# A change to a kernel

A Trainium2 kernel in raw Bass. Each change is traced through the code before it is run; then its result is given, and at the end why.

## The inputs

The reference program's inputs, by name, type and shape:

~~~text
x: float32 [8, 128, 512]
itok_B_0_7: int32 [8]
itok_B_2_6: int32 [8]
itok_B_0_23: int32 [8]
itok_Bx16_0_63: int32 [8, 16]
itok_B_207_1644: int32 [8]
L0_cond_W: float32 [512, 512]
L0_cond_Wr: float32 [8, 512]
L0_cond_A: float32 [8, 16, 512]
L0_cond_B: float32 [8, 512, 16]
L1_cond_W_gate: float32 [1376, 512]
L1_cond_W_up: float32 [1376, 512]
L1_cond_W_down: float32 [512, 1376]
L1_cond_A_gate: float32 [1, 16, 16, 512]
L1_cond_B_gate: float32 [1, 16, 1376, 16]
L1_cond_A_up: float32 [1, 16, 16, 512]
L1_cond_B_up: float32 [1, 16, 1376, 16]
L1_cond_A_down: float32 [1, 16, 16, 1376]
L1_cond_B_down: float32 [1, 16, 512, 16]
L2_cond_W: float32 [512, 512]
L2_cond_b: float32 [512]
L2_cond_lora_As: float32 [32, 512, 16]
L2_cond_lora_Bs: float32 [32, 16, 512]
L3_cond_Wq: float32 [4096, 512]
L3_cond_Wk: float32 [1024, 512]
L3_cond_Wv: float32 [1024, 512]
L3_cond_Wo: float32 [512, 4096]
L3_cond_q_norm_w: float32 [128]
L3_cond_k_norm_w: float32 [128]
L3_cond_k_cache: float32 [64, 32, 8, 128]
L3_cond_v_cache: float32 [64, 32, 8, 128]
~~~

## The kernel

This version passes the check below. Parts that the changes do not touch are left out, as marked.

~~~python
import concourse.bass as bass
from concourse import mybir
from contextlib import ExitStack
import numpy as np
P = 128
NB, T, D = 8, 128, 512
NT = NB * T
C = D // P
HALF = 512
E, R = 8, 16
F = 1376
FC = (F + P - 1) // P
FR = F - (FC - 1) * P
FG = F // R
HQ, HK, DH = 32, 8, 128
REP = HQ // HK
PAGES, PSIZE, NPP = 64, 32, 16
L = NPP * PSIZE
KC = L // P
KEYS = L + T
NGP = HK // 2
UNITS = 2 * NB
EPS = 1e-6
SCALE = 1.0 / float(np.sqrt(DH))
NEG = -1e30
TWO_PI = 2.0 * np.pi
ROUND = 1.5 * 2.0 ** 23
# ... lines 28 to 30 left out
K_ID, K_BM, K_IO, K_E, K_FR, K_P, K_END = 0, 128, 136, 648, 656, 720, 721
# ... lines 32 to 41 left out
ALU = mybir.AluOpType
ACT = mybir.ActivationFunctionType
AX = mybir.AxisListType
def build(nc, a, out):
    with ExitStack() as ctx:
        def sb(name, shape, dt=fp32):
            return ctx.enter_context(nc.sbuf_tensor(name, shape, dt))
# ... lines 49 to 53 left out
        x_scratch = nc.dram_tensor("x_scratch", (NB, P, 2, C, T), fp32, kind="Internal").ap()
        tab_scratch = nc.dram_tensor("tab_scratch", (NB, P, 4, DH), fp32, kind="Internal").ap()
        banks = ctx.enter_context(nc.psum_tensor("banks", [P, 8, 512], fp32))
        with ExitStack() as early:
            def early_sb(name, shape):
                return early.enter_context(nc.sbuf_tensor(name, shape, fp32))
# ... lines 60 to 65 left out
def layers012(nc, a, const, xT_b, acc, ints, q_w, k_w, banks):
    ident = const[:, K_ID:K_BM]
    blockmask = const[:, K_BM:K_IO]
    def bank(n):
        return banks[:, n, :]
    with ExitStack() as part1:
        ctx = part1
        def sb(name, shape, dt=fp32, stack=ctx):
            return stack.enter_context(nc.sbuf_tensor(name, shape, dt))
        def sem(name):
            return ctx.enter_context(nc.semaphore(name))
        xT_a = acc[:, :, :].rearrange("p b d -> p (b d)").rearrange("p (c t) -> p c t", c=C)
        RAW = 8
# ... lines 79 to 130 left out
        def rows(src, n, m=P):
            return src[n * P:n * P + m, :]
        def blockwise(dst, n, m=P):
            return dst[:, :, n * P:n * P + m]
        groups = []
# ... lines 136 to 154 left out
        def fr(n):
            return P if n < FC - 1 else FR
# ... lines 157 to 209 left out
        AD_TAIL = [g for g, (k, n) in enumerate(groups) if k == "ad" and 4 * n + 4 > FC - 1][0]
        GATHERED = 16 * (6 * NB + 2 * NB)
        block = ctx.enter_context(nc.Block())
        @block.sync
        def _(sp):
            sp.dma_start(const[:, :], a["shape_constants"]).then_inc(consts_in, 16)
            for k, g in sorted(ring_groups.items()):
                if k >= RAW:
                    prev = ring_groups[k - RAW]
                    sp.wait_ge(tr_filled[prev % 2], prev // 2 + 1)
                dst, src = load_of(g)
                sp.dma_start(dst, src).then_inc(raw_in[k % RAW], 16)
        @block.gpsimd
        def _(pool):
            for n, name in enumerate(("itok_B_0_7", "itok_B_207_1644")):
                pool.dma_start(ints[:, n, :], a[name].rearrange("(o b) -> o b", o=1).to_broadcast([P, NB])).then_inc(small_in, 16)
            pool.dma_start(q_w[:, :], a["L3_cond_q_norm_w"].rearrange("(o b) -> o b", o=1).to_broadcast([P, DH])).then_inc(small_in, 16)
            pool.dma_start(k_w[:, :], a["L3_cond_k_norm_w"].rearrange("(o b) -> o b", o=1).to_broadcast([P, DH])).then_inc(small_in, 16)
            pool.dma_start(bias2[:, :], a["L2_cond_b"].rearrange("(c p) -> p c", p=P), allow_slow_non_contiguous=True).then_inc(small_in, 16)
            idx = a["itok_B_2_6"].rearrange("(o b) -> o b", o=1)
            for b in range(NB):
                k = pool.value_load(idx[0:1, b:b + 1], min_val=0, max_val=15)
                rb = slice(R * b, R * b + R)
                def row(name):
                    return a[name][0][bass.ds(k, 1)].rearrange("o r d -> (o r) d")
                pool.dma_start(ag_raw[rb, :], row("L1_cond_A_gate")).then_inc(gath_in, 16)
                pool.dma_start(au_raw[rb, :], row("L1_cond_A_up")).then_inc(gath_in, 16)
                pool.dma_start(ad_raw[rb, :], row("L1_cond_A_down")).then_inc(gath_in, 16)
                pool.dma_start(bg_raw[0:FG, b, :, :], row("L1_cond_B_gate").rearrange("(g s) r -> g s r", s=R)).then_inc(gath_in, 16)
                pool.dma_start(bu_raw[0:FG, b, :, :], row("L1_cond_B_up").rearrange("(g s) r -> g s r", s=R)).then_inc(gath_in, 16)
                pool.dma_start(bd_raw[:, b, :, :], row("L1_cond_B_down").rearrange("(g s) r -> g s r", s=4)).then_inc(gath_in, 16)
            g0 = groups.index(("b0", 0))
            pool.wait_ge(raw_in[ring[g0] % RAW], 16 * (ring[g0] // RAW + 1))
            pool.tensor_copy(b0_sorted, raw[:, ring[g0] % RAW, :, :].rearrange("p c t -> p (c t)")
                             .rearrange("p (b s r) -> p s b r", b=NB, s=4)).then_inc(b0_in_order, 1)
            idx2 = a["itok_B_0_23"].rearrange("(o b) -> o b", o=1)
            for b in range(NB):
                k = pool.value_load(idx2[0:1, b:b + 1], min_val=0, max_val=31)
                pool.dma_start(a2T[:, :, R * b:R * b + R], a["L2_cond_lora_As"][bass.ds(k, 1)].rearrange("o (c p) r -> p (o c) r", p=P)).then_inc(gath_in, 16)
                pool.dma_start(b2R[R * b:R * b + R, :], a["L2_cond_lora_Bs"][bass.ds(k, 1)].rearrange("o r d -> (o r) d")).then_inc(gath_in, 16)
            pool.wait_ge(gath_in, GATHERED)
            pool.tensor_copy(bd_sorted, bd_raw.rearrange("p b s r -> p s b r"))
            pool.tensor_copy(bg_sorted[0:FG], bg_raw[0:FG].rearrange("p b s r -> p s b r"))
            pool.tensor_copy(bu_sorted[0:FG], bu_raw[0:FG].rearrange("p b s r -> p s b r")).then_inc(b_in_order, 1)
        @block.tensor
        def _(pe):
# ... lines 256 to 273 left out
            def all_copied(g):
                pe.wait_ge(tr_evac[0], (g + 1) // 2)
                pe.wait_ge(tr_evac[1], g // 2)
            def linear(wT, blocks, lhs_rank, x_of, rank_of, half):
                for n in range(C):
# ... lines 279 to 282 left out
                    for c, m in enumerate(blocks):
                        pe.matmul(dst, wT[0:m, c, n * P:(n + 1) * P], x_of(c, m, half), start=(c == 0), stop=False)
                    pe.matmul(dst, lhs_rank[:, n * P:(n + 1) * P], rank_of(half), start=False, stop=True).then_inc(lin_filled, 1)
                    done["lin"] += 1
            def rank_products(pairs, x, half):
# ... lines 288 to 340 left out
            for half in range(2):
# ... lines 342 to 344 left out
                linear(w2T, [P] * C, b2R, lambda c, m, h: xT_a[:, c, h * HALF:(h + 1) * HALF],
                       lambda h: rank_act[:, 0, h * HALF:(h + 1) * HALF], half)
        def copy_out(eng, g):
            _, dst, src = transposes_of(g)
            eng.wait_ge(tr_filled[g % 2], g // 2 + 1)
            f = nc.scalar.copy if g % 2 == 0 else nc.vector.tensor_copy
            if g == AD_TAIL:
# ... lines 352 to 355 left out
        @block.scalar
        def _(act):
            for g in range(0, END0, 2):
                copy_out(act, g)
            act.wait_ge(router_d, 1)
            nc.scalar.activation(rt[:, 0, :, 1], rt[:, 0, :, 0], ACT.Exp).then_inc(router_exp, 1)
            act.wait_ge(gateT_filled, 1)
            nc.scalar.mul(xT_b[:, 0, 0:HALF], bank(5), 2.0)
            nc.scalar.mul(xT_b[:, 0, HALF:], bank(6), 2.0).then_inc(gateT_evac, 1)
            for g in range(END0 + END0 % 2, END1, 2):
                copy_out(act, g)
            for n in range(2 * FC):
                m = fr(n % FC)
                act.wait_ge(gu_filled, n + 1)
                if n >= 2:
                    act.wait_ge(gu_evac, n - 1)
                nc.scalar.activation(silu[0:m, n % 2, :], bank(2 + 2 * (n % 2))[0:m, :], ACT.Silu).then_inc(silu_done, 1)
        @block.vector
        def _(dve):
            steps = [0]
            def link(ins):
                steps[0] += 1
                ins.then_inc(dve_step, 1)
                dve.wait_ge(dve_step, steps[0])
# ... lines 380 to 384 left out
            def per_tile(col):
                return col.to_broadcast([P, NB, E])
# ... lines 387 to 396 left out
            link(nc.vector.tensor_copy(rt[:, 5, :, 0:2], topi[:, :, 0:2]))
            nc.vector.tensor_tensor(rt[:, 0, :, 0], top[:, :, 1], top[:, :, 0], ALU.subtract).then_inc(router_d, 1)
            dve.wait_ge(router_exp, 1)
            link(nc.vector.tensor_scalar(rt[:, 0, :, 2], rt[:, 0, :, 1], 1.0, None, ALU.add))
# ... lines 401 to 414 left out
            def block_of(x, k):
                return x[:, k % C, (k // C % 2) * HALF:(k // C % 2 + 1) * HALF]
            def residual(k, dst, src):
                dve.wait_ge(lin_filled, k + 1)
                nc.vector.tensor_tensor(block_of(dst, k), bank(6 + k % 2), block_of(src, k), ALU.add).then_inc(lin_evac, 1)
# ... lines 420 to 443 left out
            for half in range(2):
                n_rank += 1
                own_rows([bank(2)], half, 2.0, n_rank)
                for k in range((4 + half) * C, (5 + half) * C):
                    dve.wait_ge(lin_filled, k + 1)
                    nc.vector.scalar_tensor_tensor(block_of(xT_b, k), bank(6 + k % 2), bias2[:, k % C:k % C + 1], block_of(xT_a, k),
                                                   ALU.add, ALU.add).then_inc(lin_evac, 1)
def place_of_weights(n, wqT, wkvT, woT):
    if n < 8:
        return wqT[:, :, :, n * P:(n + 1) * P]
    if n < 12:
        j, k = (n - 8) % 2, (n - 8) // 2
        return wkvT[:, :, :, j, k * DH:(k + 1) * DH]
    return woT[:, :, (n % 2) * REP:(n % 2 + 1) * REP, (n - 12) // 2 * P:((n - 12) // 2 + 1) * P]
def attention_setup(nc, const, xT, ints, q_w, k_w, banks, acc, lens, ident_r, x_scratch, tab_scratch):
    ident = const[:, K_ID:K_BM]
    def bank(n):
        return banks[:, n, :]
    with ExitStack() as ctx:
        def sb(name, shape, dt=fp32):
            return ctx.enter_context(nc.sbuf_tensor(name, shape, dt))
        def sem(name):
            return ctx.enter_context(nc.semaphore(name))
# ... lines 467 to 475 left out
        @block.sync
        def _(sp):
            sp.wait_ge(split_ready, 1)
            for b in range(NB):
                sp.dma_start(x_scratch[b], xs[:, :, :, b * T:(b + 1) * T].bitcast(fp32)).then_inc(stored, 16)
            sp.wait_ge(tabs_ready, 2)
            sp.dma_start(tab_scratch.rearrange("b p k d -> p b k d"), tabs[:, :, :, :]).then_inc(stored, 16)
            sp.wait_ge(stored, 16 * (NB + 1))
        @block.tensor
        def _(pe):
            for t in range(NB):
                for c in range(C):
                    last = pe.transpose(bank(t)[:, c * P:(c + 1) * P], xT[:, c, t * T:(t + 1) * T], ident)
                last.then_inc(x_filled, 1)
        @block.scalar
        def _(act):
            nc.scalar.copy(xs[:, 0, :, :], xT[:, :, :]).then_inc(hi_ready, 1)
            act.wait_ge(ang_ready, 1)
            nc.scalar.activation(ang[:, 0:2, :], ang[:, 0:2, :], ACT.Sin).then_inc(sin_ready, 1)
            for t in range(NB):
                act.wait_ge(x_filled, t + 1)
                nc.scalar.copy(acc[:, t, :], bank(t)).then_inc(x_evac, 1)
        @block.vector
        def _(dve):
            n = [0]
            def link(ins):
                n[0] += 1
                ins.then_inc(step, 1)
                dve.wait_ge(step, n[0])
            nc.vector.tensor_copy(ident_r[:, :], ident)
            link(nc.vector.tensor_copy(lens[:, :], ints[:, 1, :]))
            pos = ang[:, 3, 0:NB]
            link(nc.vector.tensor_scalar(pos, lens[:, :], const[:, K_P:K_P + 1], None, ALU.add))
            f = ang[:, 2, :].rearrange("p (b i) -> p b i", b=NB)
            link(nc.vector.tensor_tensor(f, pos.rearrange("p (b o) -> p b o", o=1).to_broadcast([P, NB, DH // 2]),
                                         const[:, K_FR:K_P].rearrange("p (o i) -> p o i", o=1).to_broadcast([P, NB, DH // 2]), ALU.mult))
            for k, shift in ((0, 0.0), (1, 0.25)):
                turns, r = ang[:, 3, :], ang[:, k, :]
                link(nc.vector.tensor_scalar(turns, ang[:, 2, :], 1.0 / TWO_PI, shift, ALU.mult, ALU.add))
                link(nc.vector.tensor_scalar(turns, turns, ROUND, None, ALU.add))
                link(nc.vector.tensor_scalar(turns, turns, -ROUND, None, ALU.add))
                link(nc.vector.scalar_tensor_tensor(r, turns, -C1, ang[:, 2, :], ALU.mult, ALU.add))
                link(nc.vector.scalar_tensor_tensor(r, turns, -C2, r, ALU.mult, ALU.add))
                link(nc.vector.scalar_tensor_tensor(r, turns, -C3, r, ALU.mult, ALU.add))
                link(nc.vector.tensor_scalar(r, r, TWO_PI * shift, None, ALU.add))
                last = nc.vector.tensor_scalar(r, r, 3.1415925, -3.1415925, ALU.min, ALU.max)
                if k == 0:
                    link(last)
            last.then_inc(ang_ready, 1)
            dve.wait_ge(hi_ready, 1)
            nc.vector.tensor_tensor(xs[:, 1, :, :], xT[:, :, :], xs[:, 0, :, :].bitcast(fp32), ALU.subtract).then_inc(split_ready, 1)
            dve.wait_ge(sin_ready, 1)
            h = DH // 2
            def rows_of(x, lo):
                return x[:, lo:lo + h].rearrange("p (o i) -> p o i", o=1).to_broadcast([P, NB, h])
            sin, cos = (ang[:, k, :].rearrange("p (b i) -> p b i", b=NB) for k in range(2))
            for k, w in enumerate((q_w, k_w)):
                nc.vector.tensor_tensor(tabs[:, :, k, 0:h], cos, rows_of(w, 0), ALU.mult)
                nc.vector.tensor_tensor(tabs[:, :, k, h:DH], cos, rows_of(w, h), ALU.mult)
                nc.vector.scalar_tensor_tensor(tabs[:, :, 2 + k, 0:h], sin, -1.0, rows_of(w, h), ALU.mult, ALU.mult)
                nc.vector.tensor_tensor(tabs[:, :, 2 + k, h:DH], sin, rows_of(w, 0), ALU.mult).then_inc(tabs_ready, 1)
def attention(nc, a, out, const, banks, acc, lens, ident_r, x_scratch, tab_scratch):
    ident = const[:, K_ID:K_BM]
    key_index = const[:, K_IO:K_E]
    def bank(n):
        return banks[:, n, :]
    QP, OUT, SNEW = bank(0), bank(2), bank(5)
    flat01 = banks[:, 0:2, :].rearrange("p n c -> p (n c)")
    QK5 = flat01[:, 0:5 * DH].rearrange("p (h d) -> p h d", h=5)
    KV = bank(1)[:, 0:2 * DH]
    VN = bank(1)[:, DH:2 * DH]
    KTN = bank(1)[:, 2 * DH:2 * DH + T]
    KTC, QT = bank(3), bank(4)
    PT = (bank(6), bank(7))
    with ExitStack() as ctx:
        def sb(name, shape, dt=fp32):
            return ctx.enter_context(nc.sbuf_tensor(name, shape, dt))
        RING = 4
        pages = sb("pages", [1, NB * NPP], i32)
        w_raw = sb("w_raw", [P, RING, D])
        wqT = sb("wqT", [P, 2, C, 2 * REP * DH], fp32r)
        wkvT = sb("wkvT", [P, 2, C, 2, 2 * DH], fp32r)
        woT = sb("woT", [P, 2, 2 * REP, D], fp32r)
        xb = sb("xb", [P, 2, C, T], fp32r)
        tab = sb("tab", [P, 4, DH])
        len_b = sb("len_b", [P, 1])
        k_raw = sb("k_raw", [P, KC, 2, DH])
        v_raw = sb("v_raw", [P, KC, 2, DH])
        mask = sb("mask", [P, L])
        unused = sb("unused", [P, REP])
# ... lines 566 to 573 left out
        v_new = [sb(f"v_new{s}", [P, DH]) for s in range(2)]
        v = [sb(f"v{s}", [P, 2, KC + 1, DH], fp32r) for s in range(2)]
        probs = [sb(f"probs{s}", [P, REP, KEYS]) for s in range(2)]
        stat = sb("stat", [P, 3, REP])
# ... lines 578 to 580 left out
        count = {}
        def sem(name, n=0):
            s = ctx.enter_context(nc.semaphore(name))
            if n:
                count[s.name] = n
            return s
        pages_in, w_in = sem("pages_in"), [sem(f"w_in{n}") for n in range(4)]
        wt_filled, wt_hi, wt_lo = sem("wt_filled"), sem("wt_hi"), sem("wt_lo")
        row_in, tab_in, len_in, k_in, v_in = sem("row_in"), sem("tab_in"), sem("len_in"), sem("k_in"), sem("v_in")
        mask_ready, power_set = sem("mask_ready"), sem("power_set")
        out_stored = sem("out_stored")
        proj_filled = sem("proj_filled", 1)
        squared = sem("squared", 1)
# ... lines 594 to 599 left out
        ktc_filled, ktc_hi, ktc_evac = sem("ktc_filled", 1), sem("ktc_hi", 1), sem("ktc_evac", 1)
        qt_filled, qt_hi, qt_evac = sem("qt_filled", 1), sem("qt_hi", 1), sem("qt_evac", 1)
        snew_filled = sem("snew_filled", 1)
        s_filled = sem("s_filled", REP)
# ... lines 604 to 607 left out
        scaled = sem("scaled", REP)
        pt_filled = sem("pt_filled", KC + 1)
        p_hi_evac, p_lo_evac = sem("p_hi_evac", KC + 1), sem("p_lo_evac", KC + 1)
        pv_done = sem("pv_done", KC + 1)
        o_hi, o_ready = sem("o_hi", 1), sem("o_ready", 1)
        out_filled, out_evac = sem("out_filled", 1), sem("out_evac", 1)
        def wait(eng, s, u, n=None):
            k = count[s.name]
            eng.wait_ge(s, (u + 2) * k + (k if n is None else n))
        def before_first(eng, sems):
            for s in sems:
                eng.sem_inc(s, 2 * count[s.name])
        def row_count(u, n):
            return (u + 2) * (n // 2)
        def loops(eng, prepare, front, unit, tail):
            with eng.Fori(0, NGP) as g:
                prepare(g)
                u0 = g * UNITS
                front(u0, 0)
                unit(u0, 0, 0, False, False, True)
                unit(u0 + 1, 1, 0, True, False, True)
                with eng.Fori(0, NB - 2) as row:
                    b = row + 1
                    u = u0 + 2 * b
                    unit(u, 0, b, True, True, True)
                    unit(u + 1, 1, b, True, True, True)
                u = u0 + 2 * (NB - 1)
                unit(u, 0, NB - 1, True, True, True)
                unit(u + 1, 1, NB - 1, True, True, False)
                tail(u + 1, 1, NB - 1)
        def pt_slot_free(eng, u, c):
            if c < 2:
                wait(eng, pv_done, u - 1)
            else:
                wait(eng, pv_done, u, c - 1)
        def flat(x):
            return x.rearrange("p h t -> p (h t)")
        block = ctx.enter_context(nc.Block())
        @block.sync
        def _(sp):
            sp.dma_start(pages[:, :], a["itok_Bx16_0_63"].rearrange("(o b) n -> o (b n)", o=1)).then_inc(pages_in, 16)
            sp.wait_ge(pages_in, 16)
            wq = a["L3_cond_Wq"].rearrange("(g n p) d -> g n p d", g=NGP, p=P)
            wk = a["L3_cond_Wk"].rearrange("(g n p) d -> g n p d", g=NGP, p=P)
            wv = a["L3_cond_Wv"].rearrange("(g n p) d -> g n p d", g=NGP, p=P)
            wo = a["L3_cond_Wo"].rearrange("(o p) (g j k) -> g o j p k", p=P, g=NGP, j=2)
            cache = {"k": a["L3_cond_k_cache"], "v": a["L3_cond_v_cache"]}
            def load_weights(g, n):
                if n < 8:
                    src = wq[bass.ds(g, 1), n]
                elif n < 12:
                    src = (wk if n < 10 else wv)[bass.ds(g, 1), n % 2]
                else:
                    src = wo[bass.ds(g, 1), (n - 12) // 2, n % 2]
                sp.wait_ge(wt_filled, g * 20 + n + 1)
                sp.dma_start(w_raw[:, n % RING, :], src.rearrange("o p d -> (o p) d")).then_inc(w_in[n % RING], 16)
            def gather(dst, kind, g, page, s):
                for n in range(NPP):
                    sp.dma_start(dst[PSIZE * (n % 4):PSIZE * (n % 4 + 1), n // 4, :, :],
                                 cache[kind][bass.ds(page[n], 1), :, bass.ds(2 * g, 2), :].rearrange("o s h d -> (o s) h d")).then_inc(s, 16)
            def load_front(g, b):
                u = g * UNITS + 2 * b
                wait(sp, proj_filled, u - 1)
                sp.dma_start(xb[:, :, :, :].bitcast(fp32), x_scratch[bass.ds(b, 1)].rearrange("o p k c t -> (o p) k c t")).then_inc(row_in, 16)
                page = [sp.value_load(pages[0:1, bass.ds(b * NPP + n, 1)], min_val=0, max_val=PAGES - 1) for n in range(NPP)]
                wait(sp, crossed, u - 1)
                sp.dma_start(tab[:, :, :], tab_scratch[bass.ds(b, 1)].rearrange("o p k d -> (o p) k d")).then_inc(tab_in, 16)
                wait(sp, ktc_filled, u - 1)
                gather(k_raw, "k", g, page, k_in)
                sp.wait_ge(mask_ready, (u + 2) // 2)
                sp.dma_start(len_b[:, :], lens[:, bass.ds(b, 1)]).then_inc(len_in, 16)
                return page
            def load_values(g, b, page):
                wait(sp, v_ready, g * UNITS + 2 * b - 1)
                gather(v_raw, "v", g, page, v_in)
            with sp.Fori(0, NGP) as g:
                for n in range(RING):
                    load_weights(g, n)
                page = load_front(g, 0)
                for n in range(RING, 20):
                    load_weights(g, n)
                load_values(g, 0, page)
                with sp.Fori(0, NB - 1) as row:
                    load_values(g, row + 1, load_front(g, row + 1))
            wait(sp, out_evac, NGP * UNITS - 1)
            sp.dma_start(out.rearrange("b t d -> t b d"), acc[:, :, :]).then_inc(out_stored, 16)
            sp.wait_ge(out_stored, 16)
        @block.tensor
        def _(pe):
            before_first(pe, [proj_filled, ktc_filled, qt_filled, snew_filled, s_filled, pt_filled, pv_done, out_filled])
            pe.sem_inc(wt_filled, RING)
            def product(dst, w, x, start, stop):
                pe.matmul(dst, w[0], x[0], start=start, stop=False)
                pe.matmul(dst, w[0], x[1], start=False, stop=False)
                return pe.matmul(dst, w[1], x[0], start=False, stop=stop)
            def halves(x, *at):
                return x[(slice(None), 0) + at], x[(slice(None), 1) + at]
            def prepare(g):
                for n in range(20):
                    pe.wait_ge(w_in[n % RING], (g * 5 + n // RING + 1) * 16)
                    if n >= 2:
                        pe.wait_ge(wt_lo, g * 20 + n - 1)
                    for c in range(C):
                        last = pe.transpose(bank(6 + n % 2)[:, c * P:(c + 1) * P], w_raw[:, n % RING, c * P:(c + 1) * P], ident)
                    last.then_inc(wt_filled, 1)
                pe.wait_ge(wt_lo, (g + 1) * 20)
            def project_q(u, j):
                if j == 0:
                    pe.wait_ge(row_in, row_count(u, 16))
                wait(pe, qn_ready, u - 1)
                for c in range(C):
                    product(QP, halves(xb, c), halves(wqT, c, slice(j * REP * DH, (j + 1) * REP * DH)), c == 0, c == C - 1)
            def project_kv(u, j):
                wait(pe, qt_evac, u - 1)
                for c in range(C):
                    last = product(KV, halves(xb, c), halves(wkvT, c, j), c == 0, c == C - 1)
                last.then_inc(proj_filled, 1)
            def cached_keys(u, j):
                if j == 0:
                    pe.wait_ge(k_in, row_count(u, 16 * NPP))
                wait(pe, masked, u - 1, 3)
                for c in range(KC):
                    last = pe.transpose(KTC[:, c * P:(c + 1) * P], k_raw[:, c, j, :], ident)
                last.then_inc(ktc_filled, 1)
            def queries(u):
                wait(pe, rotated, u)
                wait(pe, masked, u - 1, 4)
                for h in range(REP):
                    pe.transpose(QT[:, h * T:(h + 1) * T], qr[:, h, :], ident)
                pe.transpose(KTN, qr[:, REP, :], ident).then_inc(qt_filled, 1)
            def new_scores(u, s):
                wait(pe, qt_evac, u)
                wait(pe, exp_done, u - 1)
                for h in range(REP):
                    last = product(SNEW[:, h * T:(h + 1) * T], halves(qT[s], h), halves(kT[s], slice(L, KEYS)), True, True)
                last.then_inc(snew_filled, 1)
            def scores(u, s, h):
                wait(pe, ktc_evac, u)
                if h >= 2:
                    wait(pe, masked, u, h - 1)
                product(bank(3 + h % 2), halves(qT[s], h), halves(kT[s], slice(0, L)), True, True).then_inc(s_filled, 1)
            def turn_probs(u, j, c):
                if c == 0:
                    wait(pe, scaled, u)
                if c >= 2:
                    wait(pe, p_lo_evac, u, c - 1)
                for h in range(REP):
                    last = pe.transpose(PT[c % 2][:, h * T:(h + 1) * T], probs[j][:, h, c * P:(c + 1) * P], ident)
                last.then_inc(pt_filled, 1)
            def values(u, j, c):
                if c == 0:
                    wait(pe, v_ready, u)
                    wait(pe, out_evac, u - 1)
                wait(pe, p_lo_evac, u, c + 1)
                product(OUT, halves(v[j], c), halves(pT[c % 2]), c == 0, c == KC).then_inc(pv_done, 1)
            def project_out(u, j):
                wait(pe, o_ready, u)
                for h in range(REP):
                    last = product(OUT, halves(oT, slice(h * T, (h + 1) * T)), halves(woT, j * REP + h), h == 0, h == REP - 1)
                last.then_inc(out_filled, 1)
            def front(u, j):
                project_q(u, j)
                project_kv(u, j)
                cached_keys(u, j)
                queries(u)
            def finish(u, j):
                values(u, j, KC)
                project_out(u, j)
            def tail(u, j, b):
                finish(u - 1, 1 - j)
                for c in range(KC + 1):
                    turn_probs(u, j, c)
                    if c >= 1:
                        values(u, j, c - 1)
                finish(u, j)
            def unit(u, j, b, attend_last, finish_last, follow):
                if follow:
                    project_q(u + 1, 1 - j)
                if finish_last:
                    values(u - 2, j, KC)
                if follow:
                    project_kv(u + 1, 1 - j)
                if attend_last:
                    turn_probs(u - 1, 1 - j, 0)
                new_scores(u, j)
                scores(u, j, 0)
                scores(u, j, 1)
                if finish_last:
                    project_out(u - 2, j)
                for c in range(1, KC + 1):
                    if attend_last:
                        turn_probs(u - 1, 1 - j, c)
                    if c < 3:
                        scores(u, j, 1 + c)
                    if attend_last:
                        values(u - 1, 1 - j, c - 1)
                    if c == 2 and follow:
                        cached_keys(u + 1, 1 - j)
                    if c == 3 and follow:
                        queries(u + 1)
            loops(pe, prepare, front, unit, tail)
        @block.scalar
        def _(act):
            before_first(act, [squared, v_hi, ktc_hi, qt_hi, exp_done, p_hi_evac, o_hi])
            def prepare(g):
                for n in range(20):
                    act.wait_ge(wt_filled, g * 20 + n + 1 + RING)
                    nc.scalar.copy(place_of_weights(n, wqT, wkvT, woT)[:, 0], bank(6 + n % 2).rearrange("p (c t) -> p c t", c=C)).then_inc(wt_hi, 1)
            def squares(u, j):
                wait(act, proj_filled, u)
                wait(act, v_ready, u - 2)
                nc.scalar.copy(v_new[j][:, :], VN)
                wait(act, rotated, u - 1)
                nc.scalar.activation(sq[:, :, :], QK5, ACT.Square).then_inc(squared, 1)
            def cached_keys(u, j):
                wait(act, ktc_filled, u)
                wait(act, s_filled, u - 2)
                nc.scalar.copy(kT[j][:, 0, 0:L], KTC).then_inc(ktc_hi, 1)
            def queries(u, j):
                wait(act, qt_filled, u)
                nc.scalar.copy(kT[j][:, 0, L:KEYS], KTN)
                nc.scalar.copy(flat(qT[j][:, 0, :, :]), QT).then_inc(qt_hi, 1)
            def split_values(u, j):
                if j == 0:
                    act.wait_ge(v_in, row_count(u, 16 * NPP))
                wait(act, pv_done, u - 2)
                wait(act, v_ready, u - 2)
                nc.scalar.copy(v[j][:, 0, 0:KC, :], v_raw[:, :, j, :])
                nc.scalar.copy(v[j][:, 0, KC, :], v_new[j][:, :]).then_inc(v_hi, 1)
            def exps(u, h, s):
                wait(act, masked, u, h + 1)
                nc.scalar.activation(probs[s][:, h, 0:L], probs[s][:, h, 0:L], ACT.Exp, bias=stat[:, 2, h:h + 1], scale=-1.0,
                                     accum_out=sums[:, 0, h:h + 1])
                nc.scalar.activation(probs[s][:, h, L:KEYS], SNEW[:, h * T:(h + 1) * T], ACT.Exp, bias=stat[:, 2, h:h + 1], scale=SCALE,
                                     accum_out=sums[:, 1, h:h + 1]).then_inc(exp_done, 1)
            def probs_out(u, c):
                wait(act, pt_filled, u, c + 1)
                pt_slot_free(act, u, c)
                nc.scalar.copy(pT[c % 2][:, 0, :], PT[c % 2]).then_inc(p_hi_evac, 1)
            def output(u):
                wait(act, pv_done, u)
                wait(act, out_filled, u - 1)
                nc.scalar.copy(oT[:, 0, :], OUT).then_inc(o_hi, 1)
            def front(u, j):
                squares(u, j)
                cached_keys(u, j)
                queries(u, j)
            def tail(u, j, b):
                output(u - 1)
                for c in range(KC + 1):
                    probs_out(u, c)
                output(u)
            def unit(u, j, b, attend_last, finish_last, follow):
                if finish_last:
                    output(u - 2)
                if follow:
                    squares(u + 1, 1 - j)
                if attend_last:
                    probs_out(u - 1, 0)
                exps(u, 0, j)
                for c in range(1, KC + 1):
                    if attend_last:
                        probs_out(u - 1, c)
                    if c < REP:
                        exps(u, c, j)
                    if c == 2 and follow:
                        cached_keys(u + 1, 1 - j)
                    if c == 3 and follow:
                        queries(u + 1, 1 - j)
                split_values(u, j)
            loops(act, prepare, front, unit, tail)
        @block.gpsimd
        def _(pool):
            before_first(pool, [inv_rms, crossed, rotated, v_ready])
            pool.memset(half_power[:, :], -0.5).then_inc(power_set, 1)
            pool.wait_ge(power_set, 1)
            def front(u, j):
                if j == 0:
                    pool.wait_ge(tab_in, row_count(u, 16))
                wait(pool, ms_ready, u)
                wait(pool, qn_ready, u - 1)
                nc.gpsimd.tensor_tensor(ss[:, 2, :], ss[:, 1, :], half_power[:, :], ALU.pow).then_inc(inv_rms, 1)
                wait(pool, qn_ready, u)
                wait(pool, qt_filled, u - 1)
                h = DH // 2
                nc.gpsimd.tensor_tensor(qr[:, 0:REP, :], qn[:, 0:REP, :], tab[:, 0:1, :].to_broadcast([P, REP, DH]), ALU.mult)
                nc.gpsimd.tensor_tensor(qr[:, REP, :], qn[:, REP, :], tab[:, 1, :], ALU.mult)
                for lo, of in ((0, h), (h, 0)):
                    nc.gpsimd.tensor_tensor(rope_b[:, 0:REP, lo:lo + h], qn[:, 0:REP, of:of + h], tab[:, 2:3, lo:lo + h].to_broadcast([P, REP, h]), ALU.mult)
                    last = nc.gpsimd.tensor_tensor(rope_b[:, REP, lo:lo + h], qn[:, REP, of:of + h], tab[:, 3, lo:lo + h], ALU.mult)
                last.then_inc(crossed, 1)
                wait(pool, crossed, u)
                nc.gpsimd.tensor_tensor(qr[:, :, :], qr[:, :, :], rope_b[:, :, :], ALU.add).then_inc(rotated, 1)
            def split_values(u, j):
                wait(pool, v_hi, u)
                nc.gpsimd.tensor_tensor(v[j][:, 1, 0:KC, :], v_raw[:, :, j, :], v[j][:, 0, 0:KC, :].bitcast(fp32), ALU.subtract)
                nc.gpsimd.tensor_tensor(v[j][:, 1, KC, :], v_new[j][:, :], v[j][:, 0, KC, :].bitcast(fp32), ALU.subtract).then_inc(v_ready, 1)
            def nothing(*_):
                pass
            def unit(u, j, b, attend_last, finish_last, follow):
                if follow:
                    front(u + 1, 1 - j)
                split_values(u, j)
            loops(pool, nothing, front, unit, nothing)
        @block.vector
        def _(dve):
            dve.sem_inc(mask_ready, 1)
            before_first(dve, [summed, ms_ready, qn_ready, ktc_evac, newmax, masked, total, inverse,
                               scaled, p_lo_evac, qt_evac, o_ready, out_evac])
            def prepare(g):
                for n in range(20):
                    dve.wait_ge(wt_hi, g * 20 + n + 1)
                    w = place_of_weights(n, wqT, wkvT, woT)
                    nc.vector.tensor_tensor(w[:, 1], bank(6 + n % 2).rearrange("p (c t) -> p c t", c=C), w[:, 0].bitcast(fp32), ALU.subtract).then_inc(wt_lo, 1)
            def mean_squares(u):
                wait(dve, squared, u)
                nc.vector.tensor_reduce(ss[:, 0, :], sq[:, :, :], AX.X, ALU.add).then_inc(summed, 1)
                wait(dve, summed, u)
                wait(dve, inv_rms, u - 1)
                nc.vector.tensor_scalar(ss[:, 1, :], ss[:, 0, :], 1.0 / DH, EPS, ALU.mult, ALU.add).then_inc(ms_ready, 1)
            def normed(u):
                wait(dve, inv_rms, u)
                wait(dve, rotated, u - 1)
                nc.vector.tensor_tensor(qn[:, :, :], QK5, ss[:, 2, :].rearrange("p (h o) -> p h o", o=1).to_broadcast([P, 5, DH]), ALU.mult).then_inc(qn_ready, 1)
            def row_mask(u):
                dve.wait_ge(len_in, row_count(u, 16))
                wait(dve, masked, u - 1)
                nc.vector.tensor_scalar(mask[:, :], key_index, len_b[:, 0:1], NEG, ALU.is_ge, ALU.mult).then_inc(mask_ready, 1)
            def new_maxima(u):
# ... lines 937 to 939 left out
                wait(dve, newmax, u, 1)
                nc.vector.tensor_scalar(stat[:, 1, :], stat[:, 0, :], -SCALE, None, ALU.mult).then_inc(newmax, 1)
                wait(dve, newmax, u, 2)
            def maxima(u, h, s):
                wait(dve, pt_filled, u - 2)
                wait(dve, s_filled, u, h + 1)
                nc.vector.memset(unused[:, h:h + 1], 0.0)
                nc.vector.tensor_tensor_reduce(out=probs[s][:, h, 0:L], in0=bank(3 + h % 2), in1=mask[:, :], scale=-SCALE,
                                               scalar=stat[:, 1, h:h + 1], op0=ALU.add, op1=ALU.min,
                                               accum_out=stat[:, 2, h:h + 1]).then_inc(masked, 1)
# ... lines 950 to 954 left out
            def scale_probs(u, heads, s):
                wait(dve, inverse, u)
                for h in heads:
                    nc.vector.tensor_scalar(probs[s][:, h, :], probs[s][:, h, :], sums[:, 3, h:h + 1], None, ALU.mult).then_inc(scaled, 1)
            def probs_out(u, c):
                wait(dve, p_hi_evac, u, c + 1)
                nc.vector.tensor_tensor(pT[c % 2][:, 1, :], PT[c % 2], pT[c % 2][:, 0, :].bitcast(fp32), ALU.subtract).then_inc(p_lo_evac, 1)
            def queries(u, s):
                wait(dve, qt_hi, u)
                nc.vector.tensor_tensor(kT[s][:, 1, L:KEYS], KTN, kT[s][:, 0, L:KEYS].bitcast(fp32), ALU.subtract)
                nc.vector.tensor_tensor(flat(qT[s][:, 1, :, :]), QT, flat(qT[s][:, 0, :, :]).bitcast(fp32), ALU.subtract).then_inc(qt_evac, 1)
            def output(u):
                wait(dve, o_hi, u)
                nc.vector.tensor_tensor(oT[:, 1, :], OUT, oT[:, 0, :].bitcast(fp32), ALU.subtract).then_inc(o_ready, 1)
            def add_out(u, b):
                wait(dve, out_filled, u)
                wait(dve, out_evac, u - 1)
                o = acc[:, bass.ds(b, 1), :].rearrange("p o d -> p (o d)")
                nc.vector.tensor_tensor(o, OUT, o, ALU.add).then_inc(out_evac, 1)
            def cached_keys(u, s):
                wait(dve, ktc_hi, u)
                nc.vector.tensor_tensor(kT[s][:, 1, 0:L], KTC, kT[s][:, 0, 0:L].bitcast(fp32), ALU.subtract).then_inc(ktc_evac, 1)
            def front(u, j):
                row_mask(u)
                mean_squares(u)
                normed(u)
                cached_keys(u, j)
                queries(u, j)
            def tail(u, j, b):
                output(u - 1)
                add_out(u - 1, b)
                for c in range(KC + 1):
                    probs_out(u, c)
                output(u)
                add_out(u, b)
            def unit(u, j, b, attend_last, finish_last, follow):
                if finish_last:
                    output(u - 2)
                if follow:
                    mean_squares(u + 1)
                if attend_last:
                    probs_out(u - 1, 0)
                new_maxima(u)
                if j == 0:
                    dve.wait_ge(mask_ready, (u + 4) // 2)
                maxima(u, 0, j)
                if follow:
                    normed(u + 1)
                maxima(u, 1, j)
                if finish_last:
                    add_out(u - 2, b - 1)
                for c in range(1, KC + 1):
                    if attend_last:
                        probs_out(u - 1, c)
                    if c < 3:
                        maxima(u, 1 + c, j)
                    if c == 2 and follow:
                        cached_keys(u + 1, 1 - j)
                    if c == 3:
                        if follow:
                            queries(u + 1, 1 - j)
                        inverse_sums(u)
                        scale_probs(u, (0, 1), j)
                scale_probs(u, (2, 3), j)
                if j == 1 and follow:
                    row_mask(u + 1)
            loops(dve, prepare, front, unit, tail)
_INS = ['x', 'itok_B_0_7', 'itok_B_2_6', 'itok_B_0_23', 'itok_Bx16_0_63', 'itok_B_207_1644', 'L0_cond_W', 'L0_cond_Wr', 'L0_cond_A',
        'L0_cond_B', 'L1_cond_W_gate', 'L1_cond_W_up', 'L1_cond_W_down', 'L1_cond_A_gate', 'L1_cond_B_gate', 'L1_cond_A_up',
# ... lines 1024 to 1026 left out
def kernel(**inputs):
    import numpy as _np
    import concourse.bacc as _bacc
    from concourse import mybir as _mybir
# ... lines 1031 to 1035 left out
    for name, x in given.items():
        arrays[f"in_{name}"] = x
        args[name] = nc.dram_tensor(f"in_{name}", x.shape, _mybir.dt.from_np(x.dtype), kind="ExternalInput").ap()
    out = nc.dram_tensor("out_0", (NB, T, D), _mybir.dt.float32, kind="ExternalOutput").ap()
# ... lines 1040 to 1043 left out
~~~

## The check

Each version is built for the chip and then run in the instruction-level simulator with its race detector on. The run must end, and the outputs must be finite and agree with the reference within bounds. A version can fail by a data race, a semaphore race, a deadlock, NaN or inf, wrong values, a read of memory that it has not written, or a refusal by the build. The simulator fills memory that was never written with NaN and refuses most reads of bytes that still belong to an earlier tile.

## Change 1, to the kernel above

~~~diff
--- before.py
+++ after.py
@@ -550,7 +550,8 @@
     with ExitStack() as ctx:
         def sb(name, shape, dt=fp32):
             return ctx.enter_context(nc.sbuf_tensor(name, shape, dt))
-        RING = 4
+        RING = 10
+        GROUPS, QKV_GROUPS = 20, 12
         pages = sb("pages", [1, NB * NPP], i32)
         w_raw = sb("w_raw", [P, RING, D])
         wqT = sb("wqT", [P, 2, C, 2 * REP * DH], fp32r)
@@ -584,7 +585,7 @@
             if n:
                 count[s.name] = n
             return s
-        pages_in, w_in = sem("pages_in"), [sem(f"w_in{n}") for n in range(4)]
+        pages_in, w_in = sem("pages_in"), [sem(f"w_in{n}") for n in range(RING)]
         wt_filled, wt_hi, wt_lo = sem("wt_filled"), sem("wt_hi"), sem("wt_lo")
         row_in, tab_in, len_in, k_in, v_in = sem("row_in"), sem("tab_in"), sem("len_in"), sem("k_in"), sem("v_in")
         mask_ready, power_set = sem("mask_ready"), sem("power_set")
@@ -620,26 +621,31 @@
         def row_count(u, n):
             return (u + 2) * (n // 2)
         def loops(eng, prepare, front, unit, tail):
-            with eng.Fori(0, NGP) as g:
-                prepare(g)
+            def pair(g, nxt):
                 u0 = g * UNITS
-                front(u0, 0)
-                unit(u0, 0, 0, False, False, True)
-                unit(u0 + 1, 1, 0, True, False, True)
+                front(u0, 0, g)
+                unit(u0, 0, 0, False, False, True, None)
+                unit(u0 + 1, 1, 0, True, False, True, None)
                 with eng.Fori(0, NB - 2) as row:
                     b = row + 1
                     u = u0 + 2 * b
-                    unit(u, 0, b, True, True, True)
-                    unit(u + 1, 1, b, True, True, True)
+                    unit(u, 0, b, True, True, True, None)
+                    unit(u + 1, 1, b, True, True, True, None)
                 u = u0 + 2 * (NB - 1)
-                unit(u, 0, NB - 1, True, True, True)
-                unit(u + 1, 1, NB - 1, True, True, False)
-                tail(u + 1, 1, NB - 1)
+                unit(u, 0, NB - 1, True, True, True, None)
+                unit(u + 1, 1, NB - 1, True, True, False, nxt)
+                tail(u + 1, 1, NB - 1, nxt)
+            prepare(0, range(QKV_GROUPS))
+            with eng.Fori(0, NGP - 1) as g:
+                pair(g, g + 1)
+            pair(NGP - 1, None)
         def pt_slot_free(eng, u, c):
             if c < 2:
                 wait(eng, pv_done, u - 1)
             else:
                 wait(eng, pv_done, u, c - 1)
+        def weight_bank(n):
+            return bank(n % 2 if n < QKV_GROUPS else 6 + n % 2)
         def flat(x):
             return x.rearrange("p h t -> p (h t)")
         block = ctx.enter_context(nc.Block())
@@ -659,7 +665,7 @@
                     src = (wk if n < 10 else wv)[bass.ds(g, 1), n % 2]
                 else:
                     src = wo[bass.ds(g, 1), (n - 12) // 2, n % 2]
-                sp.wait_ge(wt_filled, g * 20 + n + 1)
+                sp.wait_ge(wt_filled, g * GROUPS + n + 1)
                 sp.dma_start(w_raw[:, n % RING, :], src.rearrange("o p d -> (o p) d")).then_inc(w_in[n % RING], 16)
             def gather(dst, kind, g, page, s):
                 for n in range(NPP):
@@ -684,7 +690,7 @@
                 for n in range(RING):
                     load_weights(g, n)
                 page = load_front(g, 0)
-                for n in range(RING, 20):
+                for n in range(RING, GROUPS):
                     load_weights(g, n)
                 load_values(g, 0, page)
                 with sp.Fori(0, NB - 1) as row:
@@ -702,15 +708,16 @@
                 return pe.matmul(dst, w[1], x[0], start=False, stop=stop)
             def halves(x, *at):
                 return x[(slice(None), 0) + at], x[(slice(None), 1) + at]
-            def prepare(g):
-                for n in range(20):
-                    pe.wait_ge(w_in[n % RING], (g * 5 + n // RING + 1) * 16)
-                    if n >= 2:
-                        pe.wait_ge(wt_lo, g * 20 + n - 1)
+            def prepare(g, groups):
+                for n in groups:
+                    pe.wait_ge(w_in[n % RING], (g * (GROUPS // RING) + n // RING + 1) * 16)
+                    if n == 0:
+                        wait(pe, qt_evac, g * UNITS - 1)
+                    if n >= 2 and n not in (QKV_GROUPS, QKV_GROUPS + 1):
+                        pe.wait_ge(wt_lo, g * GROUPS + n - 1)
                     for c in range(C):
-                        last = pe.transpose(bank(6 + n % 2)[:, c * P:(c + 1) * P], w_raw[:, n % RING, c * P:(c + 1) * P], ident)
+                        last = pe.transpose(weight_bank(n)[:, c * P:(c + 1) * P], w_raw[:, n % RING, c * P:(c + 1) * P], ident)
                     last.then_inc(wt_filled, 1)
-                pe.wait_ge(wt_lo, (g + 1) * 20)
             def project_q(u, j):
                 if j == 0:
                     pe.wait_ge(row_in, row_count(u, 16))
@@ -765,28 +772,41 @@
                 for h in range(REP):
                     last = product(OUT, halves(oT, slice(h * T, (h + 1) * T)), halves(woT, j * REP + h), h == 0, h == REP - 1)
                 last.then_inc(out_filled, 1)
-            def front(u, j):
+            def front(u, j, g):
+                pe.wait_ge(wt_lo, g * GROUPS + QKV_GROUPS)
                 project_q(u, j)
                 project_kv(u, j)
                 cached_keys(u, j)
+                prepare(g, range(QKV_GROUPS, GROUPS))
                 queries(u)
-            def finish(u, j):
+            def tail(u, j, b, nxt):
+                values(u - 1, 1 - j, KC)
+                turn_probs(u, j, 0)
+                if nxt is not None:
+                    prepare(nxt, [6])
+                project_out(u - 1, 1 - j)
+                for c in range(1, KC + 1):
+                    turn_probs(u, j, c)
+                    if nxt is not None:
+                        prepare(nxt, [6 + c])
+                    values(u, j, c - 1)
                 values(u, j, KC)
+                if nxt is not None:
+                    prepare(nxt, [11])
                 project_out(u, j)
-            def tail(u, j, b):
-                finish(u - 1, 1 - j)
-                for c in range(KC + 1):
-                    turn_probs(u, j, c)
-                    if c >= 1:
-                        values(u, j, c - 1)
-                finish(u, j)
-            def unit(u, j, b, attend_last, finish_last, follow):
+            def unit(u, j, b, attend_last, finish_last, follow, nxt):
                 if follow:
                     project_q(u + 1, 1 - j)
+                if nxt is not None:
+                    prepare(nxt, [0, 1, 2])
                 if finish_last:
                     values(u - 2, j, KC)
                 if follow:
                     project_kv(u + 1, 1 - j)
+                if nxt is not None:
+                    prepare(nxt, [3])
+                if attend_last and not finish_last:
+                    pe.wait_ge(wt_lo, (u + 1) // UNITS * GROUPS + GROUPS)
                 if attend_last:
                     turn_probs(u - 1, 1 - j, 0)
                 new_scores(u, j)
@@ -805,14 +825,16 @@
                         cached_keys(u + 1, 1 - j)
                     if c == 3 and follow:
                         queries(u + 1)
+                    if c in (2, 3) and nxt is not None:
+                        prepare(nxt, [2 + c])
             loops(pe, prepare, front, unit, tail)
         @block.scalar
         def _(act):
             before_first(act, [squared, v_hi, ktc_hi, qt_hi, exp_done, p_hi_evac, o_hi])
-            def prepare(g):
-                for n in range(20):
-                    act.wait_ge(wt_filled, g * 20 + n + 1 + RING)
-                    nc.scalar.copy(place_of_weights(n, wqT, wkvT, woT)[:, 0], bank(6 + n % 2).rearrange("p (c t) -> p c t", c=C)).then_inc(wt_hi, 1)
+            def prepare(g, groups):
+                for n in groups:
+                    act.wait_ge(wt_filled, g * GROUPS + n + 1 + RING)
+                    nc.scalar.copy(place_of_weights(n, wqT, wkvT, woT)[:, 0], weight_bank(n).rearrange("p (c t) -> p c t", c=C)).then_inc(wt_hi, 1)
             def squares(u, j):
                 wait(act, proj_filled, u)
                 wait(act, v_ready, u - 2)
@@ -848,18 +870,27 @@
                 wait(act, pv_done, u)
                 wait(act, out_filled, u - 1)
                 nc.scalar.copy(oT[:, 0, :], OUT).then_inc(o_hi, 1)
-            def front(u, j):
+            def front(u, j, g):
                 squares(u, j)
                 cached_keys(u, j)
+                prepare(g, range(QKV_GROUPS, GROUPS))
                 queries(u, j)
-            def tail(u, j, b):
+            def tail(u, j, b, nxt):
                 output(u - 1)
                 for c in range(KC + 1):
                     probs_out(u, c)
+                    if nxt is not None:
+                        prepare(nxt, [6 + c])
                 output(u)
-            def unit(u, j, b, attend_last, finish_last, follow):
+                if nxt is not None:
+                    prepare(nxt, [11])
+            def unit(u, j, b, attend_last, finish_last, follow, nxt):
+                if nxt is not None:
+                    prepare(nxt, [0, 1, 2])
                 if finish_last:
                     output(u - 2)
+                if nxt is not None:
+                    prepare(nxt, [3])
                 if follow:
                     squares(u + 1, 1 - j)
                 if attend_last:
@@ -874,6 +905,8 @@
                         cached_keys(u + 1, 1 - j)
                     if c == 3 and follow:
                         queries(u + 1, 1 - j)
+                    if c in (2, 3) and nxt is not None:
+                        prepare(nxt, [2 + c])
                 split_values(u, j)
             loops(act, prepare, front, unit, tail)
         @block.gpsimd
@@ -881,7 +914,7 @@
             before_first(pool, [inv_rms, crossed, rotated, v_ready])
             pool.memset(half_power[:, :], -0.5).then_inc(power_set, 1)
             pool.wait_ge(power_set, 1)
-            def front(u, j):
+            def front(u, j, g):
                 if j == 0:
                     pool.wait_ge(tab_in, row_count(u, 16))
                 wait(pool, ms_ready, u)
@@ -904,9 +937,9 @@
                 nc.gpsimd.tensor_tensor(v[j][:, 1, KC, :], v_new[j][:, :], v[j][:, 0, KC, :].bitcast(fp32), ALU.subtract).then_inc(v_ready, 1)
             def nothing(*_):
                 pass
-            def unit(u, j, b, attend_last, finish_last, follow):
+            def unit(u, j, b, attend_last, finish_last, follow, nxt):
                 if follow:
-                    front(u + 1, 1 - j)
+                    front(u + 1, 1 - j, None)
                 split_values(u, j)
             loops(pool, nothing, front, unit, nothing)
         @block.vector
@@ -914,11 +947,11 @@
             dve.sem_inc(mask_ready, 1)
             before_first(dve, [summed, ms_ready, qn_ready, ktc_evac, newmax, masked, total, inverse,
                                scaled, p_lo_evac, qt_evac, o_ready, out_evac])
-            def prepare(g):
-                for n in range(20):
-                    dve.wait_ge(wt_hi, g * 20 + n + 1)
+            def prepare(g, groups):
+                for n in groups:
+                    dve.wait_ge(wt_hi, g * GROUPS + n + 1)
                     w = place_of_weights(n, wqT, wkvT, woT)
-                    nc.vector.tensor_tensor(w[:, 1], bank(6 + n % 2).rearrange("p (c t) -> p c t", c=C), w[:, 0].bitcast(fp32), ALU.subtract).then_inc(wt_lo, 1)
+                    nc.vector.tensor_tensor(w[:, 1], weight_bank(n).rearrange("p (c t) -> p c t", c=C), w[:, 0].bitcast(fp32), ALU.subtract).then_inc(wt_lo, 1)
             def mean_squares(u):
                 wait(dve, squared, u)
                 nc.vector.tensor_reduce(ss[:, 0, :], sq[:, :, :], AX.X, ALU.add).then_inc(summed, 1)
@@ -974,22 +1007,32 @@
             def cached_keys(u, s):
                 wait(dve, ktc_hi, u)
                 nc.vector.tensor_tensor(kT[s][:, 1, 0:L], KTC, kT[s][:, 0, 0:L].bitcast(fp32), ALU.subtract).then_inc(ktc_evac, 1)
-            def front(u, j):
+            def front(u, j, g):
                 row_mask(u)
                 mean_squares(u)
                 normed(u)
                 cached_keys(u, j)
+                prepare(g, range(QKV_GROUPS, GROUPS))
                 queries(u, j)
-            def tail(u, j, b):
+            def tail(u, j, b, nxt):
                 output(u - 1)
-                add_out(u - 1, b)
                 for c in range(KC + 1):
                     probs_out(u, c)
+                    if nxt is not None:
+                        prepare(nxt, [6 + c])
+                    if c == 0:
+                        add_out(u - 1, b)
                 output(u)
+                if nxt is not None:
+                    prepare(nxt, [11])
                 add_out(u, b)
-            def unit(u, j, b, attend_last, finish_last, follow):
+            def unit(u, j, b, attend_last, finish_last, follow, nxt):
+                if nxt is not None:
+                    prepare(nxt, [0, 1, 2])
                 if finish_last:
                     output(u - 2)
+                if nxt is not None:
+                    prepare(nxt, [3])
                 if follow:
                     mean_squares(u + 1)
                 if attend_last:
@@ -1010,6 +1053,8 @@
                         maxima(u, 1 + c, j)
                     if c == 2 and follow:
                         cached_keys(u + 1, 1 - j)
+                    if c in (2, 3) and nxt is not None:
+                        prepare(nxt, [2 + c])
                     if c == 3:
                         if follow:
                             queries(u + 1, 1 - j)
~~~

### Trace

**Step 1. The hunks.**
- `RING` 4→10: `w_raw` grows. `GROUPS, QKV_GROUPS = 20, 12` are new names.
- `w_in` becomes ten semaphores.
- `loops`: `pair(g, nxt)` runs in a loop over three g, then once with constants. `prepare(0, range(12))` moves before the loop.
- `weight_bank`: groups 0–11 use banks 0/1, groups 12–19 use banks 6/7.
- SP: constants only.
- PE `prepare`: new `w_in` count, a `qt_evac` wait at n=0, no `wt_lo` wait at n=12 and 13, final `wt_lo` wait removed.
- PE `front`, `tail`, `unit`: pieces of the next pair's groups 0–11 are placed in the last unit and tail; two `wt_lo` waits are added.
- ACT and DVE: the same pieces. DVE's `add_out(u - 1, b)` moves after c=0.
- Pool: signatures only.

**Step 2. Does SBUF hold it?** `w_raw` goes from 8192 to 20480 bytes per partition. Printed tiles of `attention`: pages 512, w_raw 20480, wqT 32768, wkvT 16384, woT 32768, xb 4096, tab 2048, k_raw and v_raw 8192, mask 2048, len_b and unused 20, v_new 1024, v 10240, probs 20480, stat 48. These make 151108. Shapes implied by use for the left-out tiles, if each name is a tile of its own: sq, qn, qr, rope_b 10240; kT 10240; qT 8192; pT 8192; oT 4096; small ones about 150, together about 41110. Outside: const 2884, acc 16384, ident_r about 512, lens 32. The total is about 212030, against about 208 KiB by the Trainium skill's SBUF page. That is tight, but under. The declarations in `build` and lines 566–573 and 578–580 are left out, so the sum cannot be finished; it remains a risk and no finding.

**Step 3. Are the ring counts right?** PE gives `wt_filled` 10 at the start. Load (g,n) waits for g·20+n+1, so 20g+n−9 groups are transposed, the last being the one ten earlier in slot n%10. For g=0, n=10 this is 11: group 0 is done. PE waits `w_in[n % 10]` for (2g+n//10+1)·16: n=0 gives 16, n=10 gives 32, g=1 n=0 gives 48. Each slot has two loads per g, and the second is issued only after PE has consumed the first, so no two DMAs share one semaphore in flight.

**Step 4. Does the start hang?** PE needs groups 10 and 11 in the first `prepare`, and SP loads them after `load_front(0, 0)`. Its waits at u−1=−1 ask `proj_filled`, `crossed` and `ktc_filled` for their pre-increments, and `mask_ready` for (0+2)//2=1, which `dve.sem_inc(mask_ready, 1)` gives. PE's new `wait(pe, qt_evac, -1)` asks for 2, and DVE pre-increments 2. Loads 12–19 need groups 2–9, which PE transposes without them. Nothing waits in a circle.

**Step 5. Banks 0/1 in the last unit U=16g+15.** They hold q, k, v and `KTN` of U. Could group 0 overwrite an unread part? `wait(pe, qt_evac, g * UNITS - 1)` with g=nxt names U. DVE increments it in `queries(U)`, after `normed(U)`, which needed ACT's `squared`; ACT's `VN` copy precedes that, and the `KTN` reads precede `qt_hi` and `qt_evac`. So that one wait covers both banks. Group 1 follows in PE order. Groups 2–11 wait for `wt_lo` ≥ 20·nxt+n−1, i.e. group n−2 read by both readers. ACT reads a bank before `wt_hi` and DVE after it, so the two never share one at once.

**Step 6. Banks 6/7 with the skipped wait.** Groups 12 and 13 enter them with no `wt_lo` wait. The last tenants are `PT` of c=4 and c=3 of U. In the tail PE ran `values(u, j, KC)`, whose wait asks for `p_lo_evac` (U, 5), so all reads are done. Group 14 waits 20g+13, meaning group 12 is out. Is bank 6 free before the first `turn_probs`? In unit u0+1, `attend_last and not finish_last` holds; (16g+2)//16=g, so the wait asks 20g+20. No earlier unit of the pair touches 6/7.

**Step 7. Weights overwritten while in use?** `wqT` and `wkvT` were last read by the projections of U, in unit U−1, ahead of group 0's transposes. The Trainium skill's TensorE page says matmuls complete in program order, and ACT waits for `wt_filled`. `woT` is read through `project_out(U)` in the tail, and groups 12–19 come later in `front`. For reads, `front` waits `wt_lo` ≥ 20g+12; the first `project_out` is in unit u0+2, after the 20g+20 wait. The removed final wait is thus replaced at both places.

**Step 8. Order across engines in unit U.** PE: groups 0,1,2, `values(U-2,4)`, group 3, `turn_probs(U-1,0)`. ACT: 0,1,2, `output(U-2)`, 3, `probs_out`. DVE: 0,1,2, `output(U-2)`, 3, `probs_out`. PE's group 3 needs groups 0 and 1 only, so it does not depend on `output`, and `output` needs the `values` already issued. Group 4 ends c=2: PE needs groups up to 2; ACT reaches it after `exps(U,2)`, whose maximum DVE made at c=1. Group 5 ends c=3; DVE takes it before `inverse_sums(U)`, while ACT has `exps(U,3)` before it. The body of `inverse_sums` is left out. No cycle is printed.

**Step 9. Tail.** PE: `values(U-1,4)`, `turn_probs(U,0)`, 6, `project_out(U-1)`. Bank 6 was released by the `p_lo_evac` (U−1,5) wait. ACT: `output(U-1)`, `probs_out(U,0)`, 6. DVE: `output(U-1)`, `probs_out(U,0)`, 6, `add_out(U-1)`. At c=1 PE does turn 1, group 7 (needs 0–5), then `values(U,0)`, which waits `out_evac` of U−1, coming after DVE's group 6. That is reachable. ACT's `probs_out(U,2)` needs `pv_done` (U,1), issued at PE's c=1. At the end PE does `values(U,4)`, 11, `project_out(U)`; ACT `output(U)`, 11; DVE `output(U)`, 11, `add_out(U)`. Group 11 needs 0–9 from PE's side, so this also runs.

**Step 10. Can SP feed groups 10 and 11 in the tail?** Before them stands `load_front(g+1, 0)`: `proj_filled`, `crossed` and `ktc_filled` of U were met from unit U−1, and `mask_ready` 8(g+1)+1 was met by the row masks, the last in row 6. `load_values` with its `v_ready` comes after load 19. Loads 12–19 need groups 2–9 only.

**Step 11. The peeled last pair.** u0=48 is a Python number; `pair(NGP - 1, None)` omits every next-pair piece, and `front(..., 3)` does groups 12–19 of g=3. Groups 0–11 of g=3 came with nxt=g+1 at g=2. Pool's `front(u + 1, 1 - j, None)` and `nothing(*_)` accept the arguments. Register expressions such as `nxt * 2` and `// UNITS` are of forms already used.

**Step 12. Weighing.** No ordering fault was found. The riskiest new access is group 0's transpose into bank 0 during the last unit, closed by `wait(pe, qt_evac, g * UNITS - 1)`. The remaining doubt is SBUF space, with under 1 KiB to spare by an estimate partly over left-out lines. The forecast is that the version passes; a refusal for space would be the likeliest alternative.

Verdict before the run: it passes the check (chance of passing: 85 in 100).

### Result

The version passed the check.

## Why change 1 passed

A near version deadlocked:

~~~text
DeadlockException: Deadlock detected!
simulate(): machine quiescent with 16 timeline(s) still parked — deadlock:
  Core 0: PE waits for DVE, DVE waits for ACT, ACT waits for PE.
  The program has branches, so an instruction said to be still to come may never run.
  Core 0: PE is stuck at I-3840 (Matmult, kernel.py:719): wt_lo (Sem153) is 20 and must be >= 21. DVE I-6356 (TensorTensor, kernel.py:952) adds 1 on each pass of its loop, and DVE is stuck in that loop at I-6883; 27 more instructions would add to it.
  Core 0: DVE is stuck at I-6883 (TensorTensor, kernel.py:999): o_hi (Sem190) is 15 and must be >= 16. ACT I-5260 (TensorCopy, kernel.py:872) adds 1 on each pass of its l
~~~

From that version to this one:

~~~diff
--- before.py
+++ after.py
@@ -886,8 +886,10 @@
                     prepare(nxt, [11])
             def unit(u, j, b, attend_last, finish_last, follow, nxt):
+                if nxt is not None:
+                    prepare(nxt, [0, 1, 2])
                 if finish_last:
                     output(u - 2)
                 if nxt is not None:
-                    prepare(nxt, [0, 1, 2, 3])
+                    prepare(nxt, [3])
                 if follow:
                     squares(u + 1, 1 - j)
@@ -1026,8 +1028,10 @@
                 add_out(u, b)
             def unit(u, j, b, attend_last, finish_last, follow, nxt):
+                if nxt is not None:
+                    prepare(nxt, [0, 1, 2])
                 if finish_last:
                     output(u - 2)
                 if nxt is not None:
-                    prepare(nxt, [0, 1, 2, 3])
+                    prepare(nxt, [3])
                 if follow:
                     mean_squares(u + 1)
~~~

The order in the last unit U could most easily have broken. PE issues `prepare(nxt, [0, 1, 2])` before `values(u - 2, j, KC)`, and its group 2 waits for `wt_lo` ≥ g·20+1, so group 0 must already have been copied out by ACT and DVE. In this version both engines run `prepare(nxt, [0, 1, 2])` ahead of `output(u - 2)`, and only `prepare(nxt, [3])` follows it.

The near version had `prepare(nxt, [0, 1, 2, 3])` after `output(u - 2)` on both engines. Its message fits nxt = 1, U = 15. PE lacks `wt_lo` 21 (20+2−1) and has 20. DVE sits in `output(13)`, whose `o_hi` wait is (13+2)+1 = 16, with 15 there. ACT is reported waiting for PE, likely on `pv_done` of unit 13, which the `values` call behind PE's group 2 would raise.

The deciding rule comes from the code and the message: each engine meets its waits in its own program order, so the waits of the three orders must not close a cycle. Moving ACT or DVE alone would not do (not run): DVE needs ACT's `wt_hi`, and PE needs DVE's `wt_lo`.

Reuse of banks 0 and 1 is held separately by `wait(pe, qt_evac, g * UNITS - 1)` and the `wt_lo` waits.

On a chip. No chip run of this version is shown, and a pass in the simulator leaves that open.

The trace in hindsight. Step 8 decided it: it set out the three engines' orders in unit U and found that PE's group 3 needs groups 0 and 1 only and that `output` needs a `values` already issued. It did not spell out that group 2's wait forces ACT and DVE to take group 0 before `output`, and step 12 ranked the bank 0 transpose as riskiest, where the near run shows the order was. Step 2's total, 151108+41110+19812 = 212030 against about 208 KiB, adds up but rested partly on guesses about left-out tiles; the pass settles that the build found room. The pass also settles step 8's doubt about the left-out `inverse_sums`, as far as deadlock in the simulator goes.

To carry over. When work for the next iteration is interleaved into several engines' streams, compare where each engine places every piece relative to its other waits: a producer that needs an early piece drained before issuing a later product requires the consumers to drain it before they wait for that product.
